# A change to a kernel

A Trainium2 kernel in Tile. Each change is traced through the code before it is run; then its result is given, and at the end why.

## The reference

~~~python
import numpy as np
import jax
import jax.numpy as jnp
def _softmax(x, axis=-1):
    return jax.nn.softmax(x, axis=axis)
def _gelu(x):
    return jax.nn.gelu(x, approximate=True)
def _silu(x):
    return jax.nn.silu(x)
def _sigmoid(x):
    return jax.nn.sigmoid(x)
def _layernorm(x, axis=-1, eps=1e-05):
    m = jnp.mean(x, axis=axis, keepdims=True)
    v = jnp.var(x, axis=axis, keepdims=True)
    return (x - m) / jnp.sqrt(v + eps)
def _scatter_add(tgt, idx, src, axis=0):
    return tgt.at[idx].add(src)
def _segment_sum(src, seg, n):
    return jax.ops.segment_sum(src, seg, n)
kernel_name = 'mk_gnn_resnorm_d1_gnn_r16_c835c6'
def setup_inputs(seed: int=0):
    np.random.seed(seed)
    _w = jnp.asarray
    def _rec_inputs():
        import jax
        import jax.numpy as jnp
        _gk = jax.random.key(seed)
        x = -0.0006008 + 1.001 * jax.random.normal(jax.random.fold_in(_gk, 1), (6250, 256), jnp.float32)
        src = jax.random.randint(jax.random.fold_in(_gk, 2), (100000,), 0, 6250, jnp.int32)
        dst = jnp.minimum((6250 * jax.random.uniform(jax.random.fold_in(_gk, 3), (100000,)) ** 2.0).astype(jnp.int32), 99999)
        _o = jnp.argsort(dst, stable=True)
        src = src[_o]
        dst = dst[_o]
        edge_attr_32 = 0.000398968 + 1.00027 * jax.random.normal(jax.random.fold_in(_gk, 11), (100000, 32), jnp.float32)
        edge_type_3 = jax.random.randint(jax.random.fold_in(_gk, 13), (100000,), 0, 3, jnp.int32)
        return (x, src, dst, edge_attr_32, edge_type_3)
    x, src, dst, edge_attr_32, edge_type_3 = _rec_inputs()
    def _L0_gnn_setup():
        import jax, jax.numpy as jnp
        import numpy as np
        N_NODES = 625
        N_EDGES = 10000
        D = 256
        NUM_REL = 3
        NUM_DISTS = 32
        N_LAYERS = 3
        def _gcn_forward(x, edge_index, edge_type, edge_attr, weights, roots, biases, edge_w, edge_b):
            n = x.shape[0]
            src, dst = (edge_index[0], edge_index[1])
            ew = edge_attr @ edge_w + edge_b
            rel_masks = [(edge_type == i).astype(x.dtype) for i in range(NUM_REL)]
            inv_cnt = [1.0 / jnp.maximum(jax.ops.segment_sum(m, dst, num_segments=n), 1.0) for m in rel_masks]
            for l in range(N_LAYERS):
                residual = x
                msg = jax.nn.relu(x[src] * ew)
                out = jnp.zeros((n, D), dtype=x.dtype)
                for i in range(NUM_REL):
                    h = jax.ops.segment_sum(msg * rel_masks[i][:, None], dst, num_segments=n)
                    h = h * inv_cnt[i][:, None]
                    out = out + h @ weights[l, i]
                out = out + x @ roots[l] + biases[l]
                x = residual + jax.nn.relu(out)
            return x
        key = jax.random.key(seed)
        ks = jax.random.split(key, 12)
        s = 1.0 / np.sqrt(D)
        inp = {'x': jax.random.normal(ks[0], (N_NODES, D), dtype=jnp.float32), 'edge_index': jax.random.randint(ks[1], (2, N_EDGES), 0, N_NODES, dtype=jnp.int32), 'edge_type': jax.random.randint(ks[2], (N_EDGES,), 0, NUM_REL, dtype=jnp.int32), 'edge_attr': jax.random.normal(ks[3], (N_EDGES, NUM_DISTS), dtype=jnp.float32), 'weights': jax.random.normal(ks[4], (N_LAYERS, NUM_REL, D, D), dtype=jnp.float32) * s, 'roots': jax.random.normal(ks[5], (N_LAYERS, D, D), dtype=jnp.float32) * s, 'biases': jax.random.normal(ks[6], (N_LAYERS, D), dtype=jnp.float32) * 0.01, 'edge_w': jax.random.normal(ks[7], (NUM_DISTS, D), dtype=jnp.float32) * (1.0 / np.sqrt(NUM_DISTS)), 'edge_b': jax.random.normal(ks[8], (D,), dtype=jnp.float32) * 0.01}
        return inp
    _L0_gnn_all = _L0_gnn_setup()
    _L0_gnn_in = {k: v for k, v in _L0_gnn_all.items() if k in ('weights', 'roots', 'biases', 'edge_w', 'edge_b')}
    del _L0_gnn_all
    return {'x': x, 'src': src, 'dst': dst, 'edge_attr_32': edge_attr_32, 'edge_type_3': edge_type_3, 'L0_gnn_weights': _L0_gnn_in['weights'], 'L0_gnn_roots': _L0_gnn_in['roots'], 'L0_gnn_biases': _L0_gnn_in['biases'], 'L0_gnn_edge_w': _L0_gnn_in['edge_w'], 'L0_gnn_edge_b': _L0_gnn_in['edge_b']}
def reference(x, src, dst, edge_attr_32, edge_type_3, L0_gnn_weights, L0_gnn_roots, L0_gnn_biases, L0_gnn_edge_w, L0_gnn_edge_b):
    import jax
    import jax.numpy as jnp
    def _L0_gnn_ref(x, edge_index, edge_type, edge_attr, weights, roots, biases, edge_w, edge_b):
        import jax, jax.numpy as jnp
        import numpy as np
        N_NODES = 625
        N_EDGES = 10000
        D = 256
        NUM_REL = 3
        NUM_DISTS = 32
        N_LAYERS = 3
        def _gcn_forward(x, edge_index, edge_type, edge_attr, weights, roots, biases, edge_w, edge_b):
            n = x.shape[0]
            src, dst = (edge_index[0], edge_index[1])
            ew = edge_attr @ edge_w + edge_b
            rel_masks = [(edge_type == i).astype(x.dtype) for i in range(NUM_REL)]
            inv_cnt = [1.0 / jnp.maximum(jax.ops.segment_sum(m, dst, num_segments=n), 1.0) for m in rel_masks]
            for l in range(N_LAYERS):
                residual = x
                msg = jax.nn.relu(x[src] * ew)
                out = jnp.zeros((n, D), dtype=x.dtype)
                for i in range(NUM_REL):
                    h = jax.ops.segment_sum(msg * rel_masks[i][:, None], dst, num_segments=n)
                    h = h * inv_cnt[i][:, None]
                    out = out + h @ weights[l, i]
                out = out + x @ roots[l] + biases[l]
                x = residual + jax.nn.relu(out)
            return x
        return _gcn_forward(x, edge_index, edge_type, edge_attr, weights, roots, biases, edge_w, edge_b)
    edge_index = jnp.stack([src, dst])
    x = _layernorm(x + _L0_gnn_ref(x, edge_index, edge_type_3, edge_attr_32, L0_gnn_weights, L0_gnn_roots, L0_gnn_biases, L0_gnn_edge_w, L0_gnn_edge_b), axis=-1)
    return x
_drawn_inputs = setup_inputs
def setup_inputs(seed=0):
    import zlib
    import numpy as np
    out = dict(_drawn_inputs(seed))
    spreads = {}
    factors = {'L0_gnn_biases': 8.0, 'L0_gnn_edge_b': 8.0}
    for name, (base, spread) in spreads.items():
        noise = np.random.default_rng([zlib.crc32(name.encode()), seed]).standard_normal(out[name].shape)
        drawn = base * np.exp(spread * noise) if base else spread * noise
        out[name] = jnp.asarray(drawn.astype(out[name].dtype))
    for name, factor in factors.items():
        out[name] = (out[name] * factor).astype(out[name].dtype)
    return out
~~~

## The kernel

This version passes the check below. Parts that the changes do not touch are left out, as marked.

~~~python
from contextlib import ExitStack
import concourse.bass as bass
import concourse.tile as tile
from concourse import mybir
from concourse.masks import make_identity
from concourse._compat import with_exitstack
F32 = mybir.dt.float32
BF = mybir.dt.bfloat16
I32 = mybir.dt.int32
AF = mybir.ActivationFunctionType
ALU = mybir.AluOpType
AX = mybir.AxisListType
# ... lines 13 to 34 left out
):
    nc = tc.nc
    P = 128
    N, D = x.shape
    E, A = edge_attr.shape
    L, R = weights.shape[:2]
    NT = (N + P - 1) // P
    NP = NT * P
    K = R * NP
    HI = K // P
    NLAST = N - (NT - 1) * P
# ... lines 46 to 59 left out
    x_mid = [dram.tile([N, D], F32, name=f"x_mid{l}") for l in range(L - 1)]
# ... lines 61 to 80 left out
    before = const.tile([P, P], F32, name="before")
    nc.vector.tensor_scalar(before, rel, 0.0, None, op0=ALU.is_gt)
    after = const.tile([P, P], F32, name="after")
    nc.vector.tensor_scalar(after, rel, 0.0, None, op0=ALU.is_lt)
# ... lines 85 to 88 left out
    b_sb = const.tile([1, L, D], F32, name="b_sb")
# ... lines 90 to 93 left out
    x0 = const.tile([P, NT, D], F32, name="x0")
    nc.vector.memset(x0[:, NT - 1, :], 0.0)
    if NT > 1:
        nc.scalar.dma_start(x0[:, :NT - 1, :],
                            x[:(NT - 1) * P, :].rearrange("(c p) d -> p c d", p=P))
    nc.scalar.dma_start(x0[:NLAST, NT - 1, :], x[(NT - 1) * P:, :])
# ... lines 100 to 104 left out
    with tc.tile_pool(name="keys", bufs=1) as keys, tc.tile_pool(name="hot", bufs=3) as hot, \
# ... lines 106 to 134 left out
        nc.vector.scalar_tensor_tensor(hi, typ_i, float(NT), hi_i, op0=ALU.mult, op1=ALU.add)
# ... lines 136 to 176 left out
        nc.tensor.matmul(first_p, before, count, start=True, stop=False)
# ... lines 178 to 291 left out
    x_sb = state.tile([P, NT, D], F32, name="x_sb")
# ... lines 293 to 345 left out
    def node_phase(l, w_sb, x_in, x_out, puts):
        loads = []
        rows = sums.rearrange("(r c p) d -> c p r d", r=R, p=P)
        with tc.tile_pool(name=f"node_p{l}", bufs=2, space=PSUM) as node_p:
            for c in range(NT):
                n = P if c < NT - 1 else NLAST
# ... lines 352 to 355 left out
                nc.vector.tensor_mul(hs, h, inv[:, c::NT, None].to_broadcast([P, R, D]))
# ... lines 357 to 388 left out
    for l in range(L):
        w_sb = load_weights(l)
        puts = edge_phase(l, x if l == 0 else x_mid[l - 1], readers)
        readers = node_phase(l, w_sb, x0 if l == 0 else x_sb, x_mid[l] if l < L - 1 else None, puts)
@with_exitstack
def ordered_path(ctx, tc, x, attr_laid, A, weights, roots, biases, edge_w, edge_b, out, src, src_i, seg, place_i, consts, x_root,
# ... lines 395 to 397 left out
    N, D = x.shape
    E = src.shape[0]
    L, R = weights.shape[:2]
    NT = (N + P - 1) // P
# ... lines 402 to 408 left out
    Z, Z1 = zones_end(N, E), zone_of(N, E)
    ZU = first_zone(N, E)
    Z2U = ZU + 2 * -(-NT // 2)
# ... lines 412 to 423 left out
    x_mid = [dram.tile([N + P, D], F32, name=f"x_mid{l}") for l in range(L - 1)]
# ... lines 425 to 453 left out
    x_all = big.tile([P, NT, D], F32, name="x_all")
    acc = big.tile([P, DC + 1, R, ASIDE + 2 * P + WIN], F32, name="acc")
    inv = big.tile([P, NT, R], F32, name="inv")
# ... lines 457 to 468 left out
    nc.vector.memset(x_all[:, NT - 1, :], 0.0)
    for rows_of in x_mid:
        nc.scalar.dma_start(rows_of[N - P:N, :], x_all[:, NT - 1, :])
    src_r = big.tile(list(src_i.shape), I32, name="src_r")
    src_e = big.tile([P, 2 * FIRST], I32, name="src_e")
    came = big.tile([P, 2 * FIRST, P], F32, name="came")
# ... lines 475 to 480 left out
    def load_x(c0):
        n = min(6, NT - 1 - c0)
        if n > 0:
            nc.scalar.dma_start(x_all[:, c0:c0 + n, :], x[c0 * P:(c0 + n) * P, :].rearrange("(c p) d -> p c d", p=P))
        if c0 + 6 >= NT - 1:
            last = N - (NT - 1) * P
            nc.scalar.dma_start(x_all[:last, NT - 1, :], x[N - last:, :])
# ... lines 488 to 508 left out
    before = early_pool.tile([P, P], BF, name="before")
# ... lines 510 to 523 left out
        nc.vector.tensor_scalar(slot_i, mine, 6, 1, op0=ALU.arith_shift_right, op1=ALU.bitwise_and)
        nc.vector.scalar_tensor_tensor(slot_f, slot_i, 2.0, slot_f, op0=ALU.mult, op1=ALU.add)
        nc.vector.tensor_scalar(slot_i, mine, 7, 1, op0=ALU.arith_shift_right, op1=ALU.bitwise_and)
        nc.vector.scalar_tensor_tensor(slot_f, slot_i, 1.0, slot_f, op0=ALU.mult, op1=ALU.add)
        nc.vector.tensor_scalar(slot_i, mine, P // 2 - 1, None, op0=ALU.bitwise_and)
        if Z > Z1:
            there = src_i[:, 2 * Z1:zt]
            nc.vector.tensor_scalar(slot_i[:, 2 * Z1:], there, 7, None, op0=ALU.arith_shift_right)
            nc.vector.tensor_copy(slot_f[:, 2 * Z1:], slot_i[:, 2 * Z1:])
            nc.vector.tensor_scalar(slot_i[:, 2 * Z1:], there, P - 1, None, op0=ALU.bitwise_and)
        nc.vector.tensor_copy(meta[:, :, 0], seg[:, :zt])
        nc.vector.tensor_copy(meta[:, :, 1], slot_i)
        nc.vector.tensor_scalar(half_i, node_i, float(P // 2), float(-(P // 2)), op0=ALU.is_ge, op1=ALU.mult)
        nc.vector.tensor_add(half_i, half_i, node_i)
        nc.vector.tensor_scalar(before[:, :WK], iota_w[:, :, :WIN], node_i, None, op0=ALU.is_gt)
        nc.vector.tensor_scalar(before[:, WK:], iota_w[:, R - 1, WIN:WIN + P - WK], node_i, None, op0=ALU.is_gt)
    def sort_clear(j, n):
        t0, t1 = slots // P * j // n, slots // P * (j + 1) // n
        nc.sync.dma_start(table[t0 * P:t1 * P, :].rearrange("(t p) w -> p t w", p=P),
                          blank[:, None, :].to_broadcast([P, t1 - t0, D + 2]))
    def sort_hot(g):
        hots[g] = early_pool.tile([P, 4, WK], BF, name="sort_hot")
        for i in range(4):
            t = 4 * g + i
            nc.vector.tensor_scalar(hots[g][:, i, :], iota_w[:, :, :WIN], slot_f[:, t:t + 1], None, op0=ALU.is_equal)
            if t in (0, 2 * Z1):
                nc.vector.memset(total[:, 0, :], 0.0)
            elif i == 0:
                nc.vector.tensor_copy(total[:, 0, :], total[:, 4, :])
            nc.vector.tensor_add(total[:, i + 1, :], total[:, i, :], hots[g][:, i, :])
    def sort_count(g):
        seat = o_pool.tile([P, 2, D], F32, name="o_p")
        flat = seat.rearrange("p a d -> p (a d)")[:, :4 * WK]
        nc.tensor.matmul(flat, before, hots[g].rearrange("p t w -> p (t w)"), start=True, stop=False)
        nc.tensor.matmul(flat, full_ones, total[:, :4].rearrange("p t w -> p (t w)"), start=False, stop=True)
        nc.vector.tensor_mul(hots[g], flat.rearrange("p (t w) -> p t w", w=WK), hots[g])
        nc.vector.tensor_reduce(rank[:, 4 * g:4 * g + 4], hots[g], AX.X, ALU.add)
    def sort_end():
        most_p = o_pool.tile([P, 2, D], F32, name="o_p")
        crowd = early_pool.tile([P, 2], F32, name="crowd")
        nc.vector.tensor_reduce(crowd[:, 0:1], rank, AX.X, ALU.max)
        if Z > Z1:
            nc.vector.tensor_scalar(slot_f[:, 2 * Z1:], slot_f[:, 2 * Z1:], float(2 * (Z2U - ZU)), None, op0=ALU.add)
        nc.vector.scalar_tensor_tensor(slot_f, slot_f, float(P), rank, op0=ALU.mult, op1=ALU.add)
        nc.vector.tensor_scalar(rank, rank, P - 0.5, None, op0=ALU.is_gt)
        nc.vector.tensor_sub(aside, aside, slot_f)
        nc.vector.tensor_mul(aside, aside, rank)
        nc.vector.tensor_add(slot_f, slot_f, aside)
        nc.vector.tensor_copy(slot_i, slot_f)
        nc.tensor.transpose(most_p[:1, 0, :P], crowd[:, 0:1], ident)
        nc.vector.tensor_reduce(crowd[:1, 1:2], most_p[:1, 0, :P], AX.X, ALU.max)
        nc.vector.tensor_scalar(flag, crowd[:1, 1:2], P - 0.5, None, op0=ALU.is_gt)
    def sort_step(it):
        if it == SORT_AT - 4:
            sort_begin()
        if it == SORT_AT - 1:
            nc.vector.memset(blank[:, :D + 1], -1.0)
            nc.vector.memset(blank[:, D + 1:], float(P))
        if it >= SORT_AT and (it - SORT_AT) % CLEAR_EVERY == 0 and (it - SORT_AT) // CLEAR_EVERY < CLEARS:
            sort_clear((it - SORT_AT) // CLEAR_EVERY, CLEARS)
        if it + 1 in sort_at[:-1]:
            sort_hot(sort_at.index(it + 1))
        if it in sort_at[:-1]:
            sort_count(sort_at.index(it))
        if it == sort_at[-1]:
            sort_end()
    def find_rows():
        mine = src_i[:, 2 * order[0]:2 * (order[0] + FIRST)]
        for to, of, there in ((src_r, src_i, N + P), (src_e, mine, N)):
            nc.vector.tensor_scalar(to, of, float(P), float(there), op0=ALU.is_lt, op1=ALU.mult)
            nc.vector.scalar_tensor_tensor(to, of, float(-P), to, op0=ALU.add, op1=ALU.add)
    def find_came():
        e = 2 * P * order[0]
        nc.scalar.dma_start(came_i.rearrange("p t e -> p (t e)"),
                            src[e:e + 2 * FIRST * P][None, :].to_broadcast([P, 2 * FIRST * P]))
        for t in range(2 * FIRST):
            nc.vector.tensor_scalar(came[:, t, :], came_i[:, t, :], node_i[:, 0:1], None, op0=ALU.is_equal)
    def layer(l, r_sb, b_sb, ats, early, pools):
        h_pool = pools.enter_context(tc.tile_pool(name="h_p", bufs=2, space=PSUM))
        ew_pool = pools.enter_context(tc.tile_pool(name="ew_p", bufs=OCT // 2, space=PSUM))
# ... lines 604 to 609 stand in the diff
        take_at, turn_at, add_at = by_step(taken), by_step(turns), by_step(added)
        x_rows = x if l == 0 else x_mid[l - 1]
        w_sb = wpool.tile([P, R * DC, D], F32, name="w_sb")
        CH = DC + 1 if l == 0 else DC
        xs, ew_ps, ohs, h_ps, h_ss, o_ps, rs = {}, {}, {}, {}, {}, {}, {}
        x0s, mvs, oh_bs, t_ss, places = {}, {}, {}, {}, []
        r_next, ats_next, early_next = (None, None), {}, {}
        at_qs = {}
        seen, h_bank, ew_ss, zone, hot, row_in, waiting = [0], {}, {}, {}, {}, {}, []
        def first_of(p, n):
            return p == 0 or order[p - 1] // n != order[p] // n
        def opens(u):
            p = order.index(u)
            return p == 0 or span_of[order[p - 1]] != span_of[u]
        def closes(u):
            p = order.index(u)
            return p == steps - 1 or span_of[order[p + 1]] != span_of[u]
        def gather(u):
            if u >= ZU:
                return
            p = order.index(u)
            if p < FIRST:
                xs[u // 2] = early[u // 2]
            else:
                if first_of(p, 2):
                    xs[u // 2] = room(rows, D)
                gather_pair(nc, xs[u // 2], x_rows, src_i if l == 0 else src_r, u, after=scatter)
        def scatter():
            if waiting:
                assert it_is[0] > sort_at[-1]
                there, q, k, i = waiting.pop(0)
                t = 4 * q + 2 * k + i
                put = nc.gpsimd.indirect_dma_start(
                    out=table[:, :], out_offset=bass.IndirectOffsetOnAxis(ap=slot_i[:, t:t + 1], axis=0),
                    in_=there[:, k, i, :], in_offset=None)
                tc.declare_no_dep(put.ins, group="zone", reason="each edge has a row of its own")
                tc.add_to_no_dep_group("zone", put.ins)
        def pairs_of(q):
            return range(2 if 2 * q >= ZU else min(2, U - 2 * q))
        def rows_of(u, i):
            return xs[u // 2][:, u % 2, i, :]
        def load_ew(q):
            if 2 * q >= ZU:
                there = zone[q] = late_pool.tile([P, 2, 2, D + 2], F32, name="zone", bufs=2)
                xs[q] = there[:, :, :, :D]
                t = 4 * (q - ZU // 2)
                nc.sync.dma_start(there.rearrange("p k i w -> p (k i) w"),
                                  table[t * P:(t + 4) * P, :].rearrange("(t p) w -> p t w", p=P))
                return
            n = len(pairs_of(q))
            ew_ss[q] = late_pool.tile([P, 2, 2, D], F32, name="ew_s", bufs=3)
            nc.sync.dma_start(ew_ss[q][:, :n].rearrange("p k i d -> p (k i d)"), ew_all[q][:, :n * 2 * D])
        def keep_ew(q):
            n = len(pairs_of(q))
            if 2 * q < Z:
                there = early_pool.tile([P, 2, 2, D + 2], F32, name="keep", bufs=KEEP)
                nc.scalar.activation(there[:, :, :, :D], ew_ps[q], AF.Copy)
                nc.vector.tensor_copy(there[:, :, :, D:], meta[:, 4 * q:4 * q + 4, :].rearrange("p (k i) w -> p k i w", k=2))
                waiting.extend((there, q, k, i) for k in range(2) for i in range(2))
                return
            ew_s = early_pool.tile([P, 2, 2, D + 2], F32, name="keep", bufs=KEEP).rearrange("p k i w -> p (k i w)")
            ew_s = ew_s[:, :4 * D].rearrange("p (k i d) -> p k i d", k=2, i=2)
            nc.scalar.activation(ew_s[:, :n], ew_ps[q][:, :n], AF.Copy)
            nc.sync.dma_start(ew_all[q][:, :n * 2 * D], ew_s[:, :n].rearrange("p k i d -> p (k i d)"))
        def seed_ew(q):
            n = len(pairs_of(q))
            ew_ps[q] = ew_pool.tile([P, 2, 2, D], F32, name="ew_p")
            if 2 * q >= Z2U:
                for i in range(4):
                    nc.tensor.matmul(ew_ps[q][:, 0].rearrange("p i d -> p (i d)")[:, i * P:(i + 1) * P],
                                     row_in[q].rearrange("p k i -> p (k i)")[:, i:i + 1].to_broadcast([P, P]), ident_b,
                                     start=(i == 0), stop=(i == 3), skip_group_check=True)
                return
            if 2 * q >= ZU:
                for k in range(2):
                    half = slice(k * (P // 2), (k + 1) * (P // 2))
                    for i in range(2):
                        nc.tensor.matmul(ew_ps[q][half, 0, 0, i * P:(i + 1) * P],
                                         row_in[q][:, k, i:i + 1].to_broadcast([P, P // 2]), ident_b,
                                         start=(i == 0), stop=(i == 1), skip_group_check=True)
# ... lines 690 to 707 left out
        def expand(q):
            if 2 * q >= Z2U:
                c = 4 * (q - Z2U // 2)
                for i in range(4):
                    nc.tensor.matmul(ew_ps[q][:, i // 2, i % 2, :], hot[q][:, i, :], x_all[:, min(c + i, NT - 1), :],
# ... lines 713 to 715 left out
            for k in range(2):
                half = slice(k * (P // 2), (k + 1) * (P // 2))
                for i in range(2):
                    nc.tensor.matmul(ew_ps[q][:, k, i, :], hot[q][half, i, :], x_all[half, min(c + i, NT - 1), :],
# ... lines 720 to 733 left out
        def gather_early(p):
            u = order[p]
            if first_of(p, 2):
                early_next[u // 2] = room(rows, D)
            gather_pair(nc, early_next[u // 2], x_mid[l][:N, :], src_e, u, order[0])
# ... lines 739 to 828 left out
        def node_mul(c, part):
            n = min(P, N - c * P)
            slot = slot_of(c)
            o_p = o_ps[c, part] = (r_pool if part == 1 and c < 1 else o_pool).tile(
                [P, 2, D], F32, name="r_p" if part == 1 and c < 1 else "o_p")
            for j, r in enumerate(parts_of(c)[part]):
                for d in range(DC):
                    nc.tensor.matmul(o_p[:n, j, :], acc[:, d, r, slot:slot + n], w_sb[:, r * DC + d, :],
                                     start=(d == 0), stop=(d == DC - 1))
            if l == 0 and part == 0:
                for r in range(R):
                    nc.tensor.transpose(o_p[:n, 1, r:r + 1], acc[0:1, DC, r, slot:slot + n], ident[0:1, 0:1])
        def slot_of(c):
            return c % (RING // P) * P if c > 1 else ASIDE + c * P
        def move():
            there = acc[:, :CH, :, ASIDE + P:ASIDE + 2 * P]
            nc.vector.tensor_add(there, there, acc[:, :CH, :, P:2 * P])
        def wrap():
            nc.vector.tensor_add(acc[:, :CH, :, :WIN], acc[:, :CH, :, :WIN], acc[:, :CH, :, RING:ASIDE])
        def clear(slot):
            nc.scalar.activation(acc[:, :CH, :, slot:slot + P],
                                 zero[:, :, None, None].to_broadcast([P, CH, R, P]), AF.Copy)
            if slot == 0:
                nc.scalar.activation(acc[:, :CH, :, RING:ASIDE], zero[:, :, None, None].to_broadcast([P, CH, R, WIN]),
                                     AF.Copy)
        def node_end(c, part):
            n = min(P, N - c * P)
            o_p = o_ps[c, part]
            if l == 0 and part == 0:
                nc.vector.tensor_scalar(inv[:n, c, :], o_p[:n, 1, :R], 1.0, None, op0=ALU.max)
                nc.vector.reciprocal(inv[:n, c, :], inv[:n, c, :])
            root = x_root[:n, at_root[c], :]
            for j, r in enumerate(parts_of(c)[part]):
                nc.vector.scalar_tensor_tensor(root, o_p[:n, j, :], inv[:n, c, r:r + 1], root, op0=ALU.mult, op1=ALU.add)
            if part < len(parts_of(c)) - 1:
                return
            nc.vector.scalar_tensor_tensor(x_all[:n, c, :], root, 0.0, x_all[:n, c, :], op0=ALU.max, op1=ALU.add)
            if l < L - 1:
                to = N if c == 0 else (c - 1) * P
                nc.sync.dma_start(x_mid[l][to:to + n, :], x_all[:n, c, :])
                return
            stats = edge.tile([P, nc.vector.BN_STATS_DIM], F32, name="stats")
            nc.vector.bn_stats(stats[:n], x_all[:n, c, :])
            mv = mvs[c] = edge.tile([P, nc.vector.BN_AGGR_DIM + 1], F32, name="mv")
            nc.vector.bn_aggr(mv[:n, :nc.vector.BN_AGGR_DIM], stats[:n])
        def deviate(c):
            n = min(P, N - c * P)
            nc.scalar.activation(mvs[c][:n, 2:3], mvs[c][:n, 1:2], AF.Sqrt, bias=eps[:n])
        def norm(c):
            n = min(P, N - c * P)
            mv = mvs[c]
            nc.vector.reciprocal(mv[:n, 1:2], mv[:n, 2:3])
            nc.vector.tensor_scalar(x_all[:n, c, :], x_all[:n, c, :], mv[:n, 0:1], mv[:n, 1:2],
                                    op0=ALU.subtract, op1=ALU.mult)
            nc.sync.dma_start(out[c * P:c * P + n, :], x_all[:n, c, :])
        def load_x0(c):
            n = min(P, N - c * P)
            x0s[c] = edge.tile([P, D], F32, name="x0", bufs=2)
            if n < P:
                nc.vector.memset(x0s[c], 0.0)
            nc.sync.dma_start(x0s[c][:n, :], x[c * P:c * P + n, :])
        node_at = {s: c for c, s in enumerate(starts)}
        turns_of = [node_at[s] for s in sorted(node_at)]
        at_root = {c: (j + 2 * FIRST) % ROOTS for j, c in enumerate(turns_of)}
        root_at = {}
        for j, c in enumerate(turns_of):
            step = max(3 + int((steps - 110) * (1 - (1 - j / NT) ** 0.5)), max(root_at, default=-1) + 6)
            if j >= ROOTS:
                step = max(step, starts[turns_of[j - ROOTS]] + 5)
            assert step + 8 <= starts[c]
            root_at[step] = c
        if l > 0:
            for p, u in enumerate(order):
                if u >= ZU:
                    u -= u % 2
                    blocks = range(u - ZU, u - ZU + 2) if u < Z2U else range(2 * (u - Z2U), 2 * (u - Z2U) + 4)
                    assert all(p - 4 < starts[c] for c in blocks if 0 < c < NT), (u, p)
        for it in range(-11, max(starts) + 8):
            it_is[0] = it
            def pair(k):
# ... lines 909 to 916 stand in the diff
            if l > 0 and pair(LOAD_EW) is not None and first_of(it + LOAD_EW, 2):
                load_ew(pair(LOAD_EW) // 2)
            if l == 0 and pair(AHEAD) is not None and pair(AHEAD) < Z and first_of(it + AHEAD, 2):
                at_qs[pair(AHEAD) // 2] = load_one_at(pair(AHEAD) // 2)
            if l == 0 and pair(AHEAD) is not None and pair(AHEAD) >= Z and pair(AHEAD) // GROUP not in ats:
                ats[pair(AHEAD) // GROUP] = load_at(pair(AHEAD) // GROUP)
            if l == 0:
                sort_step(it)
            if l == 0 and it >= -4 and (it + 4) % 20 == 0 and (it + 4) // 20 * 6 < NT - 1:
                load_x((it + 4) // 20 * 6)
            if it == 10:
                nc.sync.dma_start(w_sb, weights[l].rearrange("r (c p) e -> p (r c) e", p=P))
            if l == L - 1 and it + 3 in node_at:
                load_x0(node_at[it + 3])
            if l == L - 1 and it in node_at:
                c = node_at[it]
                nc.vector.tensor_add(x_all[:, c, :], x_all[:, c, :], x0s[c])
            if l < L - 1 and it == steps - 10:
                r_next = load_root(l + 1)
            if pair(0) is not None:
                reduce(pair(0))
            for span in take_at.get(it, ()):
                take(span)
            if pair(5) is not None and first_of(it + 5, 2):
                if l == 0:
                    make_ew(pair(5) // 2)
            if pair(4) is not None and first_of(it + 4, 2) and pair(4) >= ZU:
                expand(pair(4) // 2)
            for span in turn_at.get(it, ()):
                turn(span)
            if pair(3) is not None and first_of(it + 3, 2):
                if l > 0 and it + 3 < FIRST:
                    complete(pair(3) // 2)
                if pair(3) // 2 != order[-1] // 2:
                    weigh(pair(3) // 2)
            if pair(3) is not None and pair(3) // 2 == order[-1] // 2:
                k = pair(3) % 2
                if pair(3) == order[-1]:
                    weigh_last(pair(3) // 2, k)
                else:
                    weigh(pair(3) // 2, range(k, k + 1))
            if l == 0 and pair(4) is not None and first_of(it + 4, 2):
                keep_ew(pair(4) // 2)
            if pair(6) is not None and first_of(it + 6, 2):
                seed_ew(pair(6) // 2)
            if pair(7) is not None and first_of(it + 7, 2) and pair(7) >= ZU:
                find_row(pair(7) // 2)
            if pair(5) is not None and first_of(it + 5, 2) and pair(5) >= ZU:
                choose(pair(5) // 2)
            if it - 6 in root_at:
                root_keep(root_at[it - 6])
            if it in root_at:
                root_turn(root_at[it])
            if it - 2 in root_at:
                root_turned(root_at[it - 2])
            if it - 3 in root_at:
                root_mul(root_at[it - 3])
            if it == moved:
                move()
            if it - 2 == moved:
                clear(P)
            if it - 2 in node_at:
                node_end(node_at[it - 2], 0)
            if it - 4 in node_at:
                node_end(node_at[it - 4], 1)
                if node_at[it - 4] == 0:
                    node_end(0, 2)
                clear(slot_of(node_at[it - 4]))
            if it + 1 in node_at and slot_of(node_at[it + 1]) == 0:
                wrap()
            if it in node_at:
                node_mul(node_at[it], 0)
            if it - 2 in node_at:
                node_mul(node_at[it - 2], 1)
                if node_at[it - 2] == 0:
                    node_mul(0, 2)
            if it - 5 in node_at and l == L - 1:
                deviate(node_at[it - 5])
            if it - 6 in node_at and l == L - 1:
                norm(node_at[it - 6])
            if pair(2) is not None and first_of(it + 2, 2) and pair(2) // 2 != order[-1] // 2:
                one_hot(pair(2) // 2)
            if pair(3) is not None and first_of(it + 3, 2) and pair(3) // 2 == order[-1] // 2:
                one_hot(pair(3) // 2)
            for span in add_at.get(it, ()):
                add(span)
        assert not waiting
        return (*r_next, ats_next, early_next)
    with tc.manual_schedule():
        state = (*load_root(0), {}, first_rows)
        late_pool = ident_b = None
        for l in range(L):
            if l == 1:
                only.close()
                late_pool = ctx.enter_context(tc.tile_pool(name="late", bufs=1, side="right", reuse_waits="tile"))
                ident_b = late_pool.tile([P, P], BF, name="ident_b")
                nc.vector.tensor_copy(ident_b, ident)
            with ExitStack() as pools:
                state = layer(l, *state, pools)
WIN = 40
# ... lines 1017 to 1023 stand in the diff
PARTS = 3
FIRST = 6
# ... lines 1026 to 1040 stand in the diff
    U = -(-E // (2 * P))
    node = lambda e: N * min(1.0, e / E) ** 2
    v = 2
    while v < U and node(2 * P * (v + 2)) * (1 + 3 / (2 * P * (v + 2)) ** 0.5) + 2 <= WIN:
# ... lines 1045 to 1051 stand in the diff
def first_zone(N, E):
    return -(-E // (2 * 128 * GROUP)) * GROUP
def spans_of(N, E):
    P = 128
    U = -(-E // (2 * P))
    K = first_pairs(N, E)
    Z = zone_of(N, E)
    last = last_pairs(N, E)
    node = lambda e: N * min(1.0, e / E) ** 2
    spans, u = [(0, Z)], Z
    while u < U:
        v = u + 1
        while v < U and v not in (K, last) and (v <= K or (v - K) % ZONE_EVERY):
            wide = node(2 * P * (v + 1)) - node(2 * P * u)
            if wide + 2 + 3 * wide / (2 * P * (v + 1 - u)) ** 0.5 > WIN:
                break
            v += 1
        spans.append((u, v))
        u = v
# ... lines 1071 to 1077 stand in the diff
    return sorted(lots, key=lambda s: (lots.index(s), 1) if lots.index(s) < halves else (2 * (lots.index(s) - halves), 0))
def spans_in(N, E, l):
    ZE = zones_end(N, E)
    spans = [s for s in spans_of(N, E) if s[0] >= ZE]
    return [(u, u + 2) for u in range(0, ZE, 2)] + spans if l == 0 else spans + zone_pairs(N, E)
def turned(span, Z):
    return span[0] != Z and span[1] > span[0] + 1
def first_pairs(N, E):
    P = 128
    U = -(-E // (2 * P))
    done = min(U, -(-int(E * min(1.0, (P / N) ** 0.5)) // (2 * P)) + 4)
    return -(-done // GROUP) * GROUP
def order_of(N, E, l):
    U = -(-E // 256)
    K = first_pairs(N, E)
    Z = zones_end(N, E)
    opening = [u for u, _ in spans_of(N, E) if u % 2 == 0 and u >= K]
    last = last_pairs(N, E)
    order = list(range(K, U)) + list(range(last - 1, Z - 1, -1))
    where = lambda w: order.index(min(u for u in opening if u >= w))
    if l == 0:
        for j, u in enumerate(range(Z - 2, -1, -2)):
            at = where(K + ZONE_AT + ZONE_SPACE * j) if K + ZONE_AT + ZONE_SPACE * j < U - 2 else order.index(U - 1) + 1 + 2 * j
            if u < 2 * ZONE_LAST:
                at = order.index(last - 1)
            order[at:at] = (u + 1, u)
    else:
        for j, (u, v) in enumerate(lots_in_turn(N, E)):
            at = where(K + ZONE_FROM + ZONE_EVERY * j)
            order[at:at] = range(u, v)
    at = where(K + ZONE_FROM)
    order[at:at] = range(K - 1, last - 1, -1)
    return order
def stages(N, E, share, l):
    order = order_of(N, E, l)
    Z = zones_end(N, E)
    at = {u: p for p, u in enumerate(order)}
    spans = sorted(spans_in(N, E, l), key=lambda s: min(at[s[0]], at[s[1] - 1]))
    opens = [min(at[u], at[v - 1]) for u, v in spans]
    closes = [max(at[u], at[v - 1]) for u, v in spans]
    taken, turns, added, banks = {}, {}, {}, {}
    groups, n = [], 0
    while n < len(spans):
        m = n + 1
        while m < min(n + share, len(spans)) and closes[m] - closes[m - 1] <= 4:
            m += 1
        groups.append(range(n, m))
        n = m
    for k, group in enumerate(groups):
        done = closes[group[-1]]
        late = k + 2 < len(groups)
        some = any(turned(spans[n], Z) for n in group)
        by = min(opens[groups[k + 2][0]] - 1, done + (4 if some else 3)) if late else 0
        by = max(by, done + 1 + some)
        for j, n in enumerate(group):
            s = spans[n]
            banks[s] = k, j
            added[s] = by
            if turned(s, Z):
                turns[s] = max(done + 1, by - 1)
                taken[s] = max(done + 1, turns[s] - 1)
            elif late and j < len(group) - 1:
                added[s] = max(done + 1, by - 1)
    return taken, turns, added, banks
def schedule(N, E, share, l):
    P = 128
    U = -(-E // (2 * P))
    NT = -(-N // P)
    K = first_pairs(N, E)
    last = last_pairs(N, E)
    spans = spans_in(N, E, l)
    order = order_of(N, E, l)
    added = {s: p + 1 for s, p in stages(N, E, share, l)[2].items()}
    done = []
    for c in range(NT):
        edges = E * min(1.0, (P * (c + 1) / N) ** 0.5)
        u = U if c == NT - 1 else min(U, -(-int(edges) // (2 * P)) + 4)
        done.append(max(added[s] for s in spans if K <= s[0] < U and (s[0] < u or s[0] == K)))
    node = lambda e: int(N * min(1.0, max(0.0, e / E)) ** 2)
    least = [node(2 * P * u - ASTRAY) for u in range(U)]
    most = [node(2 * P * u + ASTRAY) for u in range(U)]
    moved = done[1] + 1
    starts = [0] * NT
    step = starts[1] = max([moved + 4] + [added[s] for s in spans if last <= s[0] < K])
    for c in range(2, NT):
        step = starts[c] = max(done[c] + 2, step + 4)
    starts[0] = max(max(added.values()), step + 4)
    for u, v in spans:
# ... lines 1166 to 1168 left out
        if u >= K:
            assert all(p <= starts[c] or least[u] >= P * (c + 1) for c in range(2, NT))
            assert p <= moved or least[u] >= 2 * P
            assert all(p < starts[c] or least[u] >= P * c for c in range(8, NT, 8))
# ... lines 1173 to 1188 left out
def kernel_body(ctx, tc, x, src, dst, edge_attr, edge_type, weights, roots, biases, edge_w,
# ... lines 1190 to 1192 left out
    N, D = x.shape
    E = src.shape[0]
    NT = (N + P - 1) // P
# ... lines 1196 to 1213 left out
    src_f = keep.tile([P, 2 * FIRST], I32, name="src_f")
    place_i = keep.tile([1, U], I32, name="place_i")
    flag = keep.tile([1, 1], I32, name="flag")
    x_root = keep.tile([P, ROOTS, D], F32, name="x_root")
    with tc.tile_pool(name="look", bufs=1) as look, tc.tile_pool(name="look_p", bufs=2, space=PSUM) as look_p, \
            tc.manual_schedule():
        nc.sync.dma_start(src_f, src_laid[:, 2 * K:2 * (K + FIRST)])
# ... lines 1221 to 1232 left out
        nc.vector.tensor_scalar(limits, limits, 0.0, float(E), op0=ALU.max, op1=ALU.min)
        nc.vector.scalar_tensor_tensor(limits, limits, N / E ** 2, limits, op0=ALU.mult, op1=ALU.mult)
        first_rows = {}
        for u in schedule(N, E, 1, 0)[0][:FIRST]:
# ... lines 1237 to 1246 left out
        nc.vector.memset(base_g[:, :zone_of(N, E)], 0.0)
        for u, v in spans_of(N, E)[1:]:
# ... lines 1249 to 1304 left out
    E, A = attr.shape
# ... lines 1306 to 1339 left out
~~~

## The check

Each version is built for the chip and then run in the instruction-level simulator with its race detector on. The run must end, and the outputs must be finite and agree with the reference within bounds. A version can fail by a data race, a semaphore race, a deadlock, NaN or inf, wrong values, a read of memory that it has not written, or a refusal by the build. The simulator fills memory that was never written with NaN and refuses most reads of bytes that still belong to an earlier tile. Tile gives a tile its slot at its first write; tiles of one tag take their slots in the order in which the code first writes them, while other ready work may be reordered; a deadlock over slots is found when the kernel is built.

## Change 1, to the kernel above

~~~diff
--- before.py
+++ after.py
@@ -604,6 +604,7 @@
         share = 2 if l > 0 else 1
         order, starts, moved, _, _ = schedule(N, E, share, l)
         steps = len(order)
+        soon = min(SOON, steps - starts[NT - 1] - 5)
         taken, turns, added, banks = stages(N, E, share, l)
         span_of = {u: s for s in spans_in(N, E, l) for u in range(*s)}
         by_step = lambda steps: {p: [s for s in steps if steps[s] == p] for p in set(steps.values())}
@@ -909,8 +910,8 @@
                 return order[it + k] if 0 <= it + k < steps else None
             if pair(AHEAD) is not None:
                 gather(pair(AHEAD))
-            if l < L - 1 and 0 <= it + SOON - steps < FIRST:
-                gather_early(it + SOON - steps)
+            if l < L - 1 and 0 <= it + soon - steps < FIRST:
+                gather_early(it + soon - steps)
             if l == 0 and it == 20:
                 find_came()
                 find_rows()
@@ -1017,7 +1018,7 @@
 GAP = 8
 RING = 1024
 ASIDE = RING + WIN
-ROOTS = 23
+ROOTS = 22
 GROUP = 8
 ROWS = 8
 OCT = 4
@@ -1026,15 +1027,15 @@
 LOAD_EW = 10
 SOON = 3
 KEEP = 3
-CLEARS = 20
+CLEARS = 30
 CLEAR_EVERY = 4
 SORT_AT = 4
 SORT_EVERY = 6
-ZONE_AT = 116
-ZONE_SPACE = 24
+ZONE_AT = 168
+ZONE_SPACE = 11
 ZONE_LAST = 6
 ZONE_FROM = 12
-ZONE_EVERY = 12
+ZONE_EVERY = 8
 ASTRAY = 1024
 def zone_of(N, E):
     P = 128
@@ -1045,7 +1046,7 @@
         v += 2
     return v
 def zones_end(N, E):
-    return zone_of(N, E)
+    return spans_of(N, E)[1][1]
 def last_pairs(N, E):
     P = 128
     return int((E * (P / N) ** 0.5 - ASTRAY / 2) / (2 * P)) // 2 * 2
@@ -1071,7 +1072,7 @@
     return spans
 def zone_pairs(N, E):
     ZU = first_zone(N, E)
-    halves, blocks = -(-N // 256), 0
+    halves, blocks = -(-N // 256), -(-N // 512)
     return [(ZU + 2 * j, ZU + 2 * j + 2) for j in range(halves + blocks)]
 def lots_in_turn(N, E):
     lots, halves = zone_pairs(N, E), -(-N // 256)
~~~

### Trace

1. Hunks in order.
 - `layer` gains `soon = min(SOON, steps - starts[NT - 1] - 5)`.
 - `gather_early` is keyed on `soon`. It touches `early_next`, the `rows` tiles and reads of `x_mid[l]`.
 - `ROOTS` goes 23 to 22: `x_root` slots, `at_root`, `root_at`.
 - `CLEARS` goes 20 to 30: the DMAs that blank `table`.
 - `ZONE_AT`, `ZONE_SPACE` and `ZONE_EVERY` change, so `order_of` and the cuts in `spans_of` change.
 - `zones_end` now returns the end of the second span, which moves `Z` in `ordered_path`, `spans_in`, `order_of` and `stages`.
 - `zone_pairs` gets blocks beside halves: more `table` rows and units from `Z2U` up.

2. Sizes. N=6250, E=100000, so NT=49, U=391 and node(256w)=0.04096w².
 - `zone_of`: w=28 gives 32.1·1.035+2=35.3, accepted; w=30 gives 36.86·1.034+2=40.1, refused. Z1=28.
 - `first_pairs`: 14310 edges are 56 pairs, +4=60, rounded to K=64. `last_pairs` gives 52.
 - Second span from 28: reaching 40 gives 33.4+2+1.8=37.2; reaching 41 gives 36.7+2+1.9=40.7. The span is (28,40) and Z=40, even and a multiple of GROUP.
 - ZU=392, Z2U=442, 25 halves (392..441), 13 blocks (442..467). So `Z > Z1` becomes live.

3. Does the sort hold the second part?
 - Columns run to 2Z=80, which is 20 groups of four. `if t in (0, 2 * Z1)` restarts `total` at t=56, a multiple of 4, so `total[:, 0]` is written before its use.
 - First-part slots lie below 100; the second part uses `src >> 7`, at most 48. With WIN=40 and R=3, `iota_w[:, :, :WIN]` has 120 columns. Both parts fit.
 - The second part is then shifted by 2·(442-392)=100, the number of half slots (25·4). Blocks take 52 more, 152 tiles in all.
 - Load: 7168 edges over 98 slots is 73 each; 3072 over 49 is 63 each, against 128 rows. `sort_end` still sets `flag` on overflow.

4. Clears before scatters? 30 clears every 4 steps from 4 end at it=120. 20 groups every 6 steps put the sort's end near 124, if `sort_at` (left out) follows SORT_EVERY. The first zone pair goes in at u=232, position 168+12=180, and is kept at it=176. `assert it_is[0] > sort_at[-1]` holds. The clears and the scatters are both accesses to `table`; only scatters are exempted from each other by the "zone" group, and each has its own rows.

5. Layer 0 order. j=0..13 put u=38..12 at 232+11j up to 375. Late spans are one unit wide (two units at u above about 205 exceed WIN), so even openings exist. j=14 asks `where(386)`, which also exists. u=10..0 are below `2 * ZONE_LAST` and go before 51. The tail is 390, 11,10,...,1,0, 51..40. Pairs stay adjacent; 391 steps.

6. Are all 80 scatters issued before `assert not waiting`? Six zone pairs stand at positions 367..378, kept every two steps, the last at it=373. Each adds four tiles with KEEP=3. `gather_pair` is left out. The earlier layout has the same six-pair burst with three buffers, which needs about two scatters per gather in order not to block. At that rate four tiles need two more gathers. The loop starts at -11, so AHEAD is probably at most 11, and gathers run to it=379 or later. The 12 trailing units, down from 24, still suffice on that reading; AHEAD and `gather_pair` are unseen.

7. Layer 1 order. 38 lots at `where(76 + 8j)`, the last target 372. Cuts at every multiple of 8 from K make an opening within 4 above each target, and targets are 8 apart, so no two lots land together. Steps are 351+76=427, and 390 stands at 326+12+76=414.

8. Does a lot read `x_all` after its block is overwritten? `lots_in_turn` gives block m rank 3m and half j rank j+j//2+1.
 - B0 is at position 16. Half 0 is at 38, and `starts[1]` is about 44, so 38-4<44.
 - Half 12 (c=24) goes at u=228 while c=24 closes at about 284. Half 24 goes at 372 while c=48 waits for 390. Block 12 goes at 364.
 - The assertion over `blocks` holds with room. `min(c + i, NT - 1)` bounds c=49..51.

9. `zone` has two buffers. Could `load_ew` for lot n+2 precede the last read of lot n? Lots at 38, 44 and 54: the third loads at it=44, after the reductions at 38 and 39. In general two lots span at least 16 positions, so the load comes at least 6 later. This closes.

10. `soon`. `node_end` stores block 48 at `starts[48] + 4`, late in the iteration; `gather_early` runs early in its own, so it needs it ≥ `starts[48] + 5`. That is exactly the formula.
 - Layer 0: starts[48] is about 376, 391-376-5=10, so soon stays 3.
 - Layer 1: starts[48] is about 425, so soon is about -3. The last early gather is at starts[48]+10. `starts[0]` is at least `step + 4`, so the loop reaches at least starts[48]+11. All six run.
 - Block 0 is stored at row N, outside `x_mid[l][:N, :]`, and is patched through `came`.

11. `ROOTS`=22. `root_at` follows mostly 5+6j: j=22 gives 137 against starts[23] above 200; j=47 gives 287 against about 376. `starts[turns_of[j - ROOTS]] + 5` for j=47 is starts[26]+5, about 270. The assertion `step + 8 <= starts[c]` holds. Slot reuse stays behind node_end by that same line.

12. Window of the second zone. Nodes 32 to 66 fall in block 0, whose `acc` area at ASIDE is consumed last at starts[0]. `turned(span, Z)` now exempts (40,49), again the last span, ending at order[-1]=40. The adding code for u≥Z2U is left out, as is `choose`; nothing printed contradicts it.

13. Schedule asserts. For moved, u=84 is the first excluded start: node(21504-1024)=262≥256. Others exclude spans at +4 pairs, just ASTRAY=1024 edges. A zone pair followed by a single unit gives taken=done+1, before the third span opens at done+2.

14. PSUM flags for blocks. `seed_ew` puts four 128-column results in one 512-column bank with `start=(i == 0)`. The Trainium skill's PSUM page says the first clears the whole bank's bits and later matmuls overwrite where bits are clear; columns are disjoint, so this is right.

15. Space. `x_root` falls by 1024 bytes per partition; 24 more columns in `slot_f`, `slot_i`, `rank`, `aside` and `meta` take about 600. The change pays for its own growth.

16. Weighing. No fault follows from the printed lines. The riskiest access is the early gather of `x_mid` with fewer trailing units, closed by `soon`. What remains open is the left-out block path (`choose`, `add`) and the scatter rate. The forecast is a pass.

Verdict before the run: it passes the check (chance of passing: 72 in 100).

### Result

The version passed the check. It also gave the right result on a Trainium2 chip.

## Why change 1 passed

A near version produced NaN or inf:

~~~text
NonfiniteError: x_mid1_256 has 1280 nan elements, 3.90625% of the runs that the gather moves
~~~

From that version to this one:

~~~diff
--- before.py
+++ after.py
@@ -605,4 +605,5 @@
         order, starts, moved, _, _ = schedule(N, E, share, l)
         steps = len(order)
+        soon = min(SOON, steps - starts[NT - 1] - 5)
         taken, turns, added, banks = stages(N, E, share, l)
         span_of = {u: s for s in spans_in(N, E, l) for u in range(*s)}
@@ -910,6 +911,6 @@
             if pair(AHEAD) is not None:
                 gather(pair(AHEAD))
-            if l < L - 1 and 0 <= it + SOON - steps < FIRST:
-                gather_early(it + SOON - steps)
+            if l < L - 1 and 0 <= it + soon - steps < FIRST:
+                gather_early(it + soon - steps)
             if l == 0 and it == 20:
                 find_came()
~~~

The layout most easily breaks at the end of layer 1. `zones_end` now leaves only units 51 to 40 behind unit 390, so the last block finishes close to `steps` = 427. By `schedule`, blocks 47 and 48 wait for the same spans, which puts `starts[47]` at 420 or later and `starts[48]` at 424 or later. `node_end(node_at[it - 4], 1)` therefore stores block 48 at 428 or later.

With `SOON` = 3, `gather_early` runs at 424 to 429, so early gathers come first in program order. Tile can order a read only behind writes already issued. The message fits: 1280 NaN elements are 5 rows of 256, and 3.90625% is 5 of 128 rows of one gather from `x_mid1`. They are likely rows of block 48, stored at 6016 to 6121, or of block 47, stored at 5888 to 6015 at step 424 or later and so also after the first early gather; the message names no block. Rows from 6122 on had been zeroed at the start.

`soon = min(SOON, steps - starts[NT - 1] - 5)` moves the first early gather to `starts[48] + 5`, after the store. The last falls at `starts[48] + 10`, and the loop reaches at least `starts[48] + 11`, because `starts[0]` is at least `step + 4`. The deciding rule comes from the code; the message confirms it.

The trace in hindsight. The forecast was right. Step 10 decided it: it found the store at `starts[48] + 4`, the gather at `starts[48] + 5`, and room for all six early gathers. The near version's NaN confirms that reading.

Step 6 rested on the unseen `gather_pair` and `AHEAD`, step 4 on the unseen `sort_at`, and step 12 on the unseen adding code and `choose`. The pass settles those doubts for these inputs: all scatters are issued before `assert not waiting`, and the block path gives right values.

To carry over. When a change reorders work so that fewer steps follow the last producer, recompute the step of its last store against the first prefetch for the next layer, in every layer. A prefetch counted back from the end of the schedule can come before the store in program order and read rows not yet written.
